# A change to a kernel

A Trainium2 kernel in Tile for eight cores. Each change is traced through the code before it is run; then its result is given, and at the end why.

## The inputs

From the reference program:

~~~python
kernel_name = 'mk_sandwich_d1_jaxref_r8_a1e629'
~~~

The reference program's inputs, by name, type and shape, before any split over the cores:

~~~text
L0_attn_x: bfloat16 [4, 256, 256]
L0_attn_Wq: bfloat16 [256, 256]
L0_attn_Wk: bfloat16 [256, 256]
L0_attn_Wv: bfloat16 [256, 256]
L0_attn_Wo: bfloat16 [256, 256]
L0_ffn_ln1_w: bfloat16 [256]
L0_ffn_ln2_w: bfloat16 [256]
L0_ffn_Wq: bfloat16 [256, 4096]
L0_ffn_Wk: bfloat16 [256, 512]
L0_ffn_Wv: bfloat16 [256, 512]
L0_ffn_Wo: bfloat16 [4096, 256]
L0_ffn_Wr: bfloat16 [256, 32]
L0_ffn_expert_bias: bfloat16 [32]
L0_ffn_Wg: bfloat16 [32, 256, 128]
L0_ffn_Wu: bfloat16 [32, 256, 128]
L0_ffn_Wd: bfloat16 [32, 128, 256]
L0_ffn_Wsg: bfloat16 [256, 128]
L0_ffn_Wsu: bfloat16 [256, 128]
L0_ffn_Wsd: bfloat16 [128, 256]
~~~

## The kernel

This version passes the check below.

~~~python
import math
import numpy as np
import concourse.bass as bass
from concourse import mybir
F32 = mybir.dt.float32
F16 = mybir.dt.float16
BF = mybir.dt.bfloat16
I32 = mybir.dt.int32
AF = mybir.ActivationFunctionType
ALU = mybir.AluOpType
AX = mybir.AxisListType
PE, ACT, DVE, POOL = (getattr(mybir.EngineType, n) for n in ("PE", "Activation", "DVE", "Pool"))
EPS = 1e-5
SHIFTB = 22.0
CAPB = 105.0
CLIP = 3.75
LNS = 2.0**-28
BIG = 1e4
SCA = 0.25
SCB = 1.0 / math.sqrt(128.0)
NEG = 1e30
def input_shard_spec():
    return {"L0_attn_x": (("core_a", "core_b"), None, None)}
def _tables():
    i = np.arange(128)
    tok = np.stack([2 * i, 2 * i + 1])
    keys = np.arange(256)
    inv = 1.0 / 10000.0 ** (np.arange(0, 128, 2, dtype=np.float64) / 128)
    ang = inv[:, None] * tok.reshape(-1)[None, :]
    cos, sin = np.cos(ang), np.sin(ang)
    kang = inv[:, None] * keys[None, :]
    kcos, ksin = np.cos(kang), np.sin(kang)
    rope = [
        np.concatenate([cos, cos]),
        np.concatenate([sin, sin]),
        np.concatenate([kcos, kcos]),
        np.concatenate([-ksin, ksin]),
        np.concatenate([ksin, ksin]),
        np.concatenate([kcos, -kcos]),
    ]
    qa, qb = tok[:, :64], tok[:, 64:]
    ka, kb = keys[:128], keys[128:]
    ma = (ka[:, None, None] <= qa[None]).astype(np.float64).reshape(128, 128)
    mb = (kb[:, None, None] <= qb[None]).astype(np.float64).reshape(128, 128)
    cen = np.eye(256) - 1.0 / 256
    cen = cen.reshape(2, 128, 256).transpose(1, 0, 2).reshape(128, 512)
    seen = np.stack([ma, np.ones_like(ma), mb], axis=1).reshape(128, 384) > 0
    first = np.concatenate([ma, mb, cen, np.where(seen, CAPB / SCB, -BIG)], axis=1).astype(np.float16)
    return first, np.concatenate(rope, axis=1).astype(np.float16)
def kernel(tc, ins, outs):
    nc = tc.nc
    V, S, G, T = nc.vector, nc.scalar, nc.gpsimd, nc.tensor
    out = outs[0]
    first_np, rope_np = _tables()
    first_d = nc.inline_tensor(first_np, "tabfirst")
    rope_d = nc.inline_tensor(rope_np, "tabrope")
    r = V.partition_id() % 2
    with (
        tc.sbuf_pool(name="w", bufs=1) as W,
        tc.sbuf_pool(name="tmp", bufs=2) as TMP,
        tc.manual_schedule(engines={PE, ACT, DVE, POOL}),
    ):
        S.preload_act_table_set("natural_log_exp_and_others")
        cache = {}
        def tl(name, shape, dt, tag=None):
            if name not in cache:
                kw = {"tag": tag} if tag else {}
                cache[name] = W.tile(shape, dt, name=name, **kw)
            return cache[name]
        x = tl("x", [128, 2, 256], BF)
        nc.sync.dma_start(out=x[:].rearrange("p t d -> p (t d)"), in_=ins["L0_attn_x"][0].rearrange("(i t) d -> i (t d)", t=2))
        wa = {}
        for n, eng in (("Wq", nc.scalar), ("Wk", nc.sync), ("Wv", nc.scalar), ("Wo", nc.sync)):
            wa[n] = tl("a" + n, [128, 2, 256], BF)
            eng.dma_start(out=wa[n][:], in_=ins["L0_attn_" + n].rearrange("(c p) i -> p c i", p=128))
        first = tl("first", [128, 1152], F16)
        nc.sync.dma_start(out=first[:], in_=first_d[:, :])
        maskA = first[:, 0:256]
        limitB = first[:, 768:1152].rearrange("p (a q) -> p a q", a=3)
        center = first[:, 256:768].rearrange("p (c n) -> p c n", c=2)
        wk = tl("wk", [128, 2, 512], BF)
        wks = tl("wks", [128, 2, 512], BF)
        wv = tl("wv", [128, 2, 512], BF)
        nc.sync.dma_start(out=wk[:], in_=ins["L0_ffn_Wk"].rearrange("(c p) n -> p c n", p=128))
        rope = tl("rope", [128, 1536], F16)
        nc.sync.dma_start(out=rope[:], in_=rope_d[:, :])
        cosq, sinq = rope[:, 0:256], rope[:, 256:512]
        ktab = rope[:, 512:1536].rearrange("p (a n) -> p a n", a=2)
        nc.sync.dma_start(out=wv[:], in_=ins["L0_ffn_Wv"].rearrange("(c p) n -> p c n", p=128))
        wq = tl("wq", [128, 2, 4096], BF)
        for i in range(4):
            nc.sync.dma_start(out=wq[:, :, i * 1024 : (i + 1) * 1024], in_=ins["L0_ffn_Wq"][:, i * 1024 : (i + 1) * 1024].rearrange("(c p) n -> p c n", p=128))
        wo = tl("wo", [128, 32, 256], BF)
        for i in range(4):
            nc.sync.dma_start(out=wo[:, i * 8 : (i + 1) * 8, :], in_=ins["L0_ffn_Wo"][i * 1024 : (i + 1) * 1024, :].rearrange("(h p) n -> p h n", p=128))
        wsg = tl("wsg", [128, 2, 128], BF)
        wsu = tl("wsu", [128, 2, 128], BF)
        wsd = tl("wsd", [128, 256], BF)
        nc.sync.dma_start(out=wsg[:], in_=ins["L0_ffn_Wsg"].rearrange("(p c) n -> p c n", c=2))
        nc.sync.dma_start(out=wsu[:], in_=ins["L0_ffn_Wsu"].rearrange("(p c) n -> p c n", c=2))
        wg, wu, wd = [], [], []
        for i in range(4):
            g_ = tl(f"wg{i}", [128, 8, 2, 128], BF)
            u_ = tl(f"wu{i}", [128, 8, 2, 128], BF)
            d_ = tl(f"wd{i}", [128, 8, 256], BF)
            nc.sync.dma_start(out=g_[:].rearrange("p e c i -> p e (c i)"), in_=ins["L0_ffn_Wg"][i * 8 : i * 8 + 8].rearrange("e (p c) i -> p e (c i)", c=2))
            nc.sync.dma_start(out=u_[:].rearrange("p e c i -> p e (c i)"), in_=ins["L0_ffn_Wu"][i * 8 : i * 8 + 8].rearrange("e (p c) i -> p e (c i)", c=2))
            if i == 0:
                nc.sync.dma_start(out=wsd[:], in_=ins["L0_ffn_Wsd"][:, :])
            nc.sync.dma_start(out=d_[:], in_=ins["L0_ffn_Wd"][i * 8 : i * 8 + 8].rearrange("e p n -> p e n"))
            wg.append(g_)
            wu.append(u_)
            wd.append(d_)
        wz = tl("wz", [128, 512], BF)
        V.memset(wz[:], 0.0)
        identb = tl("identb", [128, 128], BF)
        ident = tl("ident", [128, 128], F16)
        ones = tl("ones", [128, 128], BF)
        cst = tl("cst", [128, 8], F32)
        G.memset(identb[:], 1.0)
        G.affine_select(out=identb[:], in_=identb[:], pattern=[[1, 128]], base=0, channel_multiplier=-1, compare_op=ALU.is_equal, fill=0.0)
        G.tensor_copy(out=ident[:], in_=identb[:])
        identf = tl("identf", [128, 128], F32)
        for i, v in enumerate((EPS, -SHIFTB, math.log(LNS), EPS * EPS, 1e-30)):
            G.memset(cst[:, i : i + 1], v)
        eps_c, shift_c, lns_c, eps2_c, tiny_c = (cst[:, i : i + 1] for i in range(5))
        wT = {}
        for n in ("Wq", "Wk"):
            wT[n] = tl("T" + n, [128, 2, 16, 32], BF)
            G.memset(wT[n][:], 0.0)
        wop = tl("wop", [128, 2, 16, 32], BF)
        VA = tl("VA", [128, 2, 16, 32], F16)
        G.memset(wop[:], 0.0)
        G.tensor_copy(out=wop[:, :, :, 0:16], in_=wa["Wo"][:].rearrange("p o (h d) -> p o h d", d=16))
        G.memset(VA[:], 0.0)
        G.memset(ones[:], 1.0)
        ln1 = tl("ln1", [128, 2], BF)
        ln2 = tl("ln2", [128, 2], BF)
        ebias = tl("ebias", [128, 32], BF)
        wr = tl("wr", [128, 2, 32], BF)
        G.dma_start(out=ln1[:], in_=ins["L0_ffn_ln1_w"].rearrange("(c p) -> p c", p=128), allow_slow_non_contiguous=True)
        G.dma_start(out=ln2[:], in_=ins["L0_ffn_ln2_w"].rearrange("(p c) -> p c", c=2))
        G.dma_start(out=ebias[:], in_=ins["L0_ffn_expert_bias"][:].partition_broadcast(128))
        G.dma_start(out=wr[:], in_=ins["L0_ffn_Wr"].rearrange("(p c) n -> p c n", c=2))
        wks_v = wks[:].rearrange("p c (k s d) -> p (c k) s d", k=4, s=2)
        wk_v = wk[:].rearrange("p c (k s d) -> p (c k) s d", k=4, s=2)
        for s in range(2):
            G.tensor_copy(out=wks_v[:, :, s, :], in_=wk_v[:, :, 1 - s, :])
        ln1f = tl("ln1f", [128, 2], F32)
        ln2f = tl("ln2f", [128, 2], F32)
        ebf = tl("ebf", [128, 32], F32)
        cos_o = tl("cos_o", [128, 128], F16)
        sin_o = tl("sin_o", [128, 128], F16)
        limit_o = tl("limit_o", [128, 3, 64], F16)
        def own_tables():
            for dst, src in ((cos_o, cosq), (sin_o, sinq)):
                V.tensor_copy(out=dst[:].rearrange("p (o n) -> p o n", o=1), in_=src.rearrange("p (t n) -> p t n", t=2)[:, bass.ds(r, 1), :])
            V.tensor_copy(out=limit_o[:].rearrange("p a (o n) -> p a o n", o=1), in_=limitB.rearrange("p a (t n) -> p a t n", t=2)[:, :, bass.ds(r, 1), :])
        acc = tl("acc", [128, 2], F32)
        rB = tl("rB", [128, 32], F32)
        def rsqrt(dst, src, n, bias=eps_c, scale=1.0):
            lnv = TMP.tile([128, 2], F32, name="lnv")
            S.activation(lnv[:, 0:n], src, AF.Ln, bias=bias, scale=scale)
            S.activation(dst, lnv[:, 0:n], AF.Exp, scale=-0.5)
        def stats(src, mv):
            st = TMP.tile([128, 6], F32, name="bnst")
            V.bn_stats(out=st[:], in_=src)
            V.bn_aggr(out=mv, in_=st[:])
        onef = tl("onef", [128, 1], F32)
        G.memset(onef[:], 1.0)
        ok = tl("ok", [128, 6], F32)
        clip = tl("clip", [128, 512], F16)
        def clipped(c):
            qk = cache["QK"][:, c].rearrange("p a q -> p (a q)")
            sq = tl("clipq", [128, 512], F16)
            G.tensor_tensor(out=sq[:], in0=qk, in1=qk, op=ALU.mult)
            G.tensor_tensor(out=sq[:] if c else clip[:], in0=sq[:], in1=sq[:], op=ALU.mult)
            if c:
                G.tensor_tensor(out=clip[:], in0=clip[:], in1=sq[:], op=ALU.add)
        def in_range(part):
            okr = tl("okr", [128, 32], F32)
            if part == 0:
                V.tensor_reduce(ok[:, 4:5], clip[:], axis=AX.X, op=ALU.max)
            elif part == 1:
                V.tensor_scalar(ok[:, 4:5], ok[:, 4:5], CLIP**4 - 2.0, None, ALU.is_lt)
                V.tensor_scalar(okr[:], rB[:], math.exp(SHIFTB - CAPB + 1), None, ALU.is_gt)
                V.tensor_reduce(ok[:, 1:2], acc[:, 0:2], axis=AX.X, op=ALU.add)
            else:
                V.scalar_tensor_tensor(okr[:], rB[:], 1e36, okr[:], ALU.is_lt, ALU.mult, accum_out=ok[:, 0:1])
                V.scalar_tensor_tensor(ok[:, 3:4], ok[:, 1:2], 100.0, ok[:, 4:5], ALU.is_lt, ALU.mult)
                V.scalar_tensor_tensor(ok[:, 3:4], ok[:, 0:1], 32.0, ok[:, 3:4], ALU.is_ge, ALU.mult)
        def rows_in_range(PB):
            oki = tl("oki", [1, 1], I32)
            pk = PB.tile([1, 1], F32, name="pk", tag="b")
            T.matmul(pk[:], ok[:, 3:4], onef[:], start=True, stop=True)
            V.tensor_copy(out=oki[:], in_=pk[:])
            return oki
        def attention(safe, PO):
            scores_pool = tc.psum_pool(name="ps", bufs=2)
            PS = scores_pool.__enter__()
            def bank():
                return PO.tile([128, 512], F32, name="o", tag="o")
            def warm(n):
                ps = bank()
                for _ in range(n):
                    T.matmul(ps[:], wz[:, 0:128], wz[:], start=True, stop=True)
            dia = tl("dia", [128, 2, 128], F16)
            def diagonal(t, scale):
                V.tensor_scalar(dia[:, t, :], ident[:], scale, None, ALU.mult)
            def transposes(src, dst, evac):
                pt = [PO.tile([128, 256], F32, name="pt", tag="o") for _ in range(2)]
                for c in range(2):
                    for t in range(2):
                        T.matmul(pt[c][:].rearrange("p (i t) -> p t i", t=2)[:, t], src[:, t, c * 128 : c * 128 + 128], dia[:, t, :], start=True, stop=True)
                for c in range(2):
                    evac(c, dst[:, c, :], pt[c][:])
            def weight(n):
                pt = PO.tile([128, 2, 2, 128], BF, name="ptw", tag="o")
                for ic in range(2):
                    for oc in range(2):
                        T.transpose(pt[:, ic, oc, :], wa[n][:, oc, ic * 128 : ic * 128 + 128], identb[:])
                if n == "Wv":
                    wT[n] = tl("T" + n, [128, 2, 256], BF)
                    V.tensor_copy(out=wT[n][:], in_=pt[:].rearrange("p i o q -> p i (o q)"))
                else:
                    S.mul(wT[n][:, :, :, 0:16], pt[:].rearrange("p i o (h d) -> p i (o h) d", d=16), 0.5 if n == "Wq" else 2.0)
            mv = tl("mv0", [128, 2, 2], F32)
            rs = tl("rs0", [128, 2], F32)
            for t in range(2):
                stats(x[:, t, :], mv[:, t, :])
            rsqrt(rs[:], mv[:, :, 1], 2)
            h = tl("h", [128, 2, 256], F16)
            for t in range(2):
                V.tensor_scalar(h[:, t, :], x[:, t, :], mv[:, t, 0:1], None, ALU.subtract)
            if not safe:
                warm(5)
                weight("Wq")
                weight("Wk")
                warm(2)
            for t in range(2):
                diagonal(t, rs[:, t : t + 1])
            hT = tl("hT", [128, 2, 256], F16)
            transposes(h, hT, lambda c, o, i: (V.tensor_copy if c else S.copy)(out=o, in_=i))
            if not safe:
                weight("Wv")
            QK = tl("QK", [128, 4, 2, 256], F16)
            def qk(c):
                ps = bank()
                for i, n in enumerate(("Wq", "Wk")):
                    for ic in range(2):
                        rhs = hT[:, ic, :].rearrange("p (s f t) -> p s t f", s=2, t=2) if i == 0 else hT[:, ic, :]
                        T.matmul(ps[:, i * 256 : i * 256 + 256], wT[n][:, ic, 4 * c : 4 * c + 4, :].rearrange("p h d -> p (h d)"), rhs, start=ic == 0, stop=ic == 1)
                dst = QK[:, c].rearrange("p a q -> p (a q)")
                if safe:
                    S.copy(out=dst, in_=ps[:])
                else:
                    V.tensor_scalar(dst, ps[:], CLIP, -CLIP, ALU.min, ALU.max)
            def valuesA():
                pv = bank()
                for k in range(2):
                    for ic in range(2):
                        T.matmul(pv[:, k * 256 : k * 256 + 256], hT[:, ic, k * 128 : k * 128 + 128], wT["Wv"][:, ic, :], start=ic == 0, stop=ic == 1)
                V.tensor_copy(out=VA[:, :, :, 0:16], in_=pv[:].rearrange("p (k h d) -> p k h d", k=2, d=16))
            PA = tl("big", [128, 6144], F16)[:].bitcast(BF).rearrange("p (h q) -> p h q", h=16)
            if safe:
                bT = tl("bT", [128, 256], BF)
                V.tensor_scalar(bT[:], maskA, 0.5, -NEG, ALU.is_lt, ALU.mult)
                bQ = tl("bQ", [128, 2, 128], BF)
                pt = PO.tile([128, 2, 128], BF, name="ptb", tag="o")
                for s in range(2):
                    T.transpose(pt[:, s, :], bT[:, s * 128 : s * 128 + 128], identb[:])
                V.tensor_copy(out=bQ[:], in_=pt[:])
                nmx = tl("nmx", [128, 4], F32)
                nmb = tl("nmb", [128, 4], BF)
                dg = tl("dg", [128, 4, 128], BF)
            def neg_max(ps, col):
                V.tensor_reduce(nmx[:, col : col + 1], ps, axis=AX.X, op=ALU.max, negate=True)
                V.tensor_copy(out=nmb[:, col : col + 1], in_=nmx[:, col : col + 1])
                V.tensor_scalar(nmx[:, col : col + 1], nmb[:, col : col + 1], 1.0, None, ALU.mult)
                V.tensor_scalar(dg[:, col, :], identb[:], nmx[:, col : col + 1], None, ALU.mult)
            sA_ = {}
            def scoresA(hp):
                c, j0 = hp // 2, 2 * (hp % 2)
                ps = PS.tile([128, 2, 512], F32, name="s", tag="s")
                for i in range(2):
                    rows = slice(32 * (j0 + i), 32 * (j0 + i) + 16)
                    q, k = QK[rows, c, 0, :], QK[rows, c, 1, :]
                    if safe:
                        for s in range(2):
                            pm = bank()
                            T.matmul(pm[:, 0 : 128 * (s + 1)], q[:, s * 128 : s * 128 + 128], k[:, 0 : 128 * (s + 1)], start=True, stop=False, skip_group_check=True)
                            T.matmul(pm[:, s * 128 : s * 128 + 128], identb[:], bQ[:, s, :], start=False, stop=True, skip_group_check=True)
                            neg_max(pm[:, 0 : 128 * (s + 1)], 2 * i + s)
                    T.matmul(ps[:, i, 0:256], k[:, 0:128], q, start=True, stop=not safe, skip_group_check=True)
                    T.matmul(ps[:, i, 256:384], k[:, 128:256], q[:, 128:256], start=not safe, stop=not safe, skip_group_check=True)
                    if safe:
                        for s in range(2):
                            T.matmul(ps[:, i, s * 128 : s * 128 + 128], ones[:], dg[:, 2 * i + s, :], start=False, stop=False, skip_group_check=True)
                        T.matmul(ps[:, i, 256:384], ones[:], dg[:, 2 * i + 1, :], start=False, stop=False, skip_group_check=True)
                        T.matmul(ps[:, i, 0:128], identb[:], bT[:, 0:128], start=False, stop=False, skip_group_check=True)
                        T.matmul(ps[:, i, 256:384], identb[:], bT[:, 128:256], start=False, stop=True, skip_group_check=True)
                pa = PA[:, 2 * hp : 2 * hp + 2, :]
                sA_[hp] = (pa, ps)
            def expA(hp):
                pa, ps = sA_.pop(hp)
                S.activation(pa, ps[:, :, 0:384], AF.Exp, scale=SCA)
                if not safe:
                    diag = pa.rearrange("p h (a q) -> p h a q", a=3)[:, :, 0:3:2, :]
                    V.tensor_tensor(out=diag, in0=diag, in1=maskA.rearrange("p (a q) -> p a q", a=2).unsqueeze(1).to_broadcast([128, 2, 2, 128]), op=ALU.mult)
            oA, sA = [], []
            def avA(c):
                if c % 2 == 0:
                    oA.append(bank())
                    sA.append(PO.tile([128, 512], F32, name="sA", tag="pw", bufs=1) if c else bank())
                for dst, ls in ((sA[-1], None), (oA[-1], VA)):
                    o = dst[:, (c % 2) * 256 : (c % 2) * 256 + 256]
                    for k in range(2):
                        for j in range(4):
                            hd = 4 * c + j
                            lhs = ones[:, 0:32] if ls is None else VA[:, k, hd, :]
                            rows = slice(32 * j, 32 * j + 32)
                            if k == 0:
                                T.matmul(o[rows, :], lhs, PA[:, hd, 0:256], start=True, stop=False, skip_group_check=True)
                            else:
                                T.matmul(o[rows, 128:256], lhs, PA[:, hd, 256:384], start=False, stop=True, skip_group_check=True)
            OAT = tl("OAT", [128, 4, 256], F16)
            def normA(half):
                ln = TMP.tile([128, 512], F32, name="lnS", tag="f0")
                rb = TMP.tile([128, 512], F32, name="rb", tag="f1")
                S.activation(ln[:], sA[half][:], AF.Ln, bias=tiny_c, scale=LNS)
                S.activation(rb[:], ln[:], AF.Exp, scale=-1.0, bias=lns_c, accum_out=acc[:, half : half + 1])
                for i in range(2):
                    V.tensor_tensor(
                        out=OAT[:, 2 * half + i, :].rearrange("p (t s f) -> p s t f", t=2, s=2),
                        in0=oA[half][:, i * 256 : i * 256 + 256].rearrange("p (s t f) -> p s t f", t=2, s=2),
                        in1=rb[:, i * 256 : i * 256 + 256].rearrange("p (s t f) -> p s t f", t=2, s=2),
                        op=ALU.mult,
                    )
            def project_weight(c2):
                wT["Wo"] = tl("TWo", [128, 4, 256], F16)
                pw = PO.tile([128, 512], F32, name="pwo", tag="pw", bufs=1)
                for i in range(2):
                    c = 2 * c2 + i
                    for oc in range(2):
                        T.matmul(pw[:, i * 256 : i * 256 + 256], wop[:, oc, 4 * c : 4 * c + 4, :].rearrange("p h d -> p (h d)"), center[:, oc, :], start=oc == 0, stop=oc == 1)
                V.tensor_copy(out=wT["Wo"][:, 2 * c2 : 2 * c2 + 2, :].rearrange("p c n -> p (c n)"), in_=pw[:])
            qk(0)
            qk(1)
            xc = tl("xc", [128, 2, 256], F32)
            for t in range(2):
                V.tensor_scalar(xc[:, t, :], x[:, t, :], mv[:, t, 0:1], None, ALU.subtract)
            scoresA(0)
            scoresA(1)
            qk(2)
            expA(0)
            scoresA(2)
            qk(3)
            expA(1)
            scoresA(3)
            valuesA()
            if not safe:
                G.tensor_copy(out=identf[:], in_=identb[:])
                for c in range(3):
                    clipped(c)
                G.tensor_copy(out=ln1f[:], in_=ln1[:])
                G.tensor_copy(out=ln2f[:], in_=ln2[:])
                G.tensor_copy(out=ebf[:], in_=ebias[:])
                clipped(3)
            for hp in range(2, 8):
                expA(hp)
                if hp + 2 < 8:
                    scoresA(hp + 2)
                if not safe and hp in (2, 4):
                    project_weight(hp // 4)
                if hp % 2 == 1:
                    avA(hp // 2 - 1)
            if not safe:
                own_tables()
            normA(0)
            avA(3)
            normA(1)
            wo_ps = [bank(), bank()]
            for c2 in range(2):
                for t in range(2):
                    for c in (2 * c2, 2 * c2 + 1):
                        T.matmul(wo_ps[t][:, 0:256], OAT[:, c, t * 128 : t * 128 + 128], wT["Wo"][:, c, :], start=c == 0, stop=c == 3)
            if not safe:
                warm(9)
            sw1 = tl("sw1", [128, 4], F32)
            rs1 = tl("rs1", [128, 2], F32)
            ss1 = tl("ss1", [128, 4], F32)
            rs2 = tl("rs2", [128, 2], F32)
            xc1 = tl("xc1", [128, 2, 256], F16)
            def mean_square(t, src, dst):
                if t:
                    stats(src, dst[:, 1:3])
                else:
                    sq = TMP.tile([128, 256], F32, name="sqx", tag="f1")
                    S.activation(sq[:], src, AF.Square, scale=1.0 / 16, accum_out=dst[:, 0:1])
            for t in range(2):
                mean_square(t, wo_ps[t][:, 0:256], sw1)
            for t in range(2):
                rsqrt(rs1[:, t : t + 1], sw1[:, 2 * t : 2 * t + 1], 1)
                V.scalar_tensor_tensor(xc1[:, t, :], wo_ps[t][:, 0:256], rs1[:, t : t + 1], xc[:, t, :], ALU.mult, ALU.add)
            for t in range(2):
                mean_square(t, xc1[:, t, :], ss1)
            for t in range(2):
                rsqrt(rs2[:, t : t + 1], ss1[:, 2 * t : 2 * t + 1], 1, bias=eps2_c, scale=1.0 + EPS)
                diagonal(t, rs2[:, t : t + 1])
            hbT = tl("hbT", [128, 2, 256], F16)
            def evac_ln1(c, o, i):
                if c:
                    V.tensor_scalar(o, i, ln1f[:, c : c + 1], None, ALU.mult)
                else:
                    S.activation(o, i, AF.Copy, scale=ln1f[:, c : c + 1])
            transposes(xc1, hbT, evac_ln1)
            hbo = tl("hbo", [128, 2, 128], F16)
            V.tensor_copy(out=hbo[:].unsqueeze(3), in_=hbT[:].rearrange("p c (i t) -> p c i t", t=2)[:, :, :, bass.ds(r, 1)])
            def residuals():
                mo = tl("mo", [128, 1], F32)
                so = tl("so", [128, 1], F32)
                xco = tl("xco", [128, 256], F16)
                x1o = tl("x1o", [128, 256], F32)
                hso = tl("hso", [128, 256], F32)
                rso = tl("rso", [128, 1], F32)
                V.tensor_copy(out=mo[:], in_=mv[:, bass.ds(r, 1), 0])
                V.tensor_copy(out=so[:], in_=ss1[:].rearrange("p (t k) -> p t k", k=2)[:, bass.ds(r, 1), 0])
                V.tensor_copy(out=xco[:].rearrange("p (o n) -> p o n", o=1), in_=xc1[:, bass.ds(r, 1), :])
                rsqrt(rso[:], so[:], 1)
                G.tensor_scalar(hso[:], xco[:], rso[:], None, ALU.mult)
                G.tensor_scalar(x1o[:], xco[:], mo[:], None, ALU.add)
            KR = tl("KR", [128, 4, 2, 256], F16)
            VB = tl("VB", [128, 2, 4, 129], F16)
            if not safe:
                G.memset(VB[:, :, :, 128:129], 1.0)
            def keys(kv):
                ps = bank()
                for a, w in enumerate((wk, wks)):
                    for ic in range(2):
                        T.matmul(ps[:, a * 256 : a * 256 + 256], w[:, ic, kv * 128 : kv * 128 + 128], hbT[:, ic, :], start=ic == 0, stop=ic == 1)
                k16 = TMP.tile([128, 512], F16, name="k16", tag="t0")
                S.copy(out=k16[:], in_=ps[:])
                return k16
            def rotate(kv, k16):
                engs = (V, G if kv >= 2 else V)
                ms = [TMP.tile([128, 512], F16, name=f"m{a}", tag=f"t{1 + a}") for a in range(2)]
                for a, eng in enumerate(engs):
                    eng.tensor_tensor(out=ms[a][:], in0=k16[:], in1=ktab[:, a, :], op=ALU.mult)
                for a, eng in enumerate(engs):
                    eng.tensor_tensor(out=KR[:, kv, a, :], in0=ms[a][:, 0:256], in1=ms[a][:, 256:512], op=ALU.add)
            def values(k):
                ps = bank()
                for ic in range(2):
                    T.matmul(ps[:], hbT[:, ic, k * 128 : k * 128 + 128], wv[:, ic, :], start=ic == 0, stop=ic == 1)
                S.copy(out=VB[:, k, :, 0:128], in_=ps[:].rearrange("p (v d) -> p v d", v=4))
            QC = tl("big", [128, 6144], F16)[:, 0:4096].rearrange("p (g q) -> p g q", g=8)
            QS = tl("QS", [128, 8, 512], F16)
            def queries(g):
                ps = bank()
                for i in range(4):
                    hd = 4 * g + i
                    for ic in range(2):
                        T.matmul(ps[:, i * 128 : i * 128 + 128], wq[:, ic, hd * 128 : hd * 128 + 128], hbo[:, ic, :], start=ic == 0, stop=ic == 1)
                q16 = TMP.tile([128, 512], F16, name="q16", tag="f1")
                S.copy(out=q16[:], in_=ps[:])
                turn(G, QS, sin_o, g, q16)
                if g < 3:
                    turn(V, QC, cos_o, g, q16)
                else:
                    later.append((g, q16))
            def turn(eng, dst, tab, g, q16):
                eng.tensor_tensor(
                    out=dst[:, g, :].rearrange("p (h q) -> p h q", h=4),
                    in0=q16[:].rearrange("p (h q) -> p h q", h=4),
                    in1=tab[:].unsqueeze(1).to_broadcast([128, 4, 128]),
                    op=ALU.mult,
                )
            later = []
            if safe:
                bTo = tl("bTo", [128, 2, 64], BF)
                V.tensor_scalar(bTo[:], limit_o[:, 0:3:2, :], 0.0, -NEG, ALU.is_lt, ALU.mult)
                bF = tl("bF", [128, 2, 128], BF)
                V.memset(bF[:], 0.0)
                V.memset(bF[:, 1, 0:64], -NEG)
                V.tensor_copy(out=bF[:, 0, 0:64], in_=bTo[:, 0, :])
                V.tensor_copy(out=bF[:, 1, 64:128], in_=bTo[:, 1, :])
                bQo = tl("bQo", [128, 2, 128], BF)
                pt = PO.tile([128, 2, 128], BF, name="ptb", tag="o")
                for s in range(2):
                    T.transpose(pt[:, s, :], bF[:, s, :], identb[:])
                V.tensor_copy(out=bQo[:], in_=pt[:])
            OB = {}
            OBT = tl("OBT", [128, 32, 128], F16)
            st = {}
            PBt = [tl(f"pB{i}", [128, 4, 256], BF) for i in range(2)]
            if not safe:
                for i in range(2):
                    G.memset(PBt[i][:, :, 0:64], 0.0)
            def parts(g):
                return (slice(0, 2), slice(2, 4)) if g in (0, 7) else (slice(0, 4),)
            def scoresB(g):
                kv = g // 2
                qc, qs = QC[:, g, :], QS[:, g, :]
                half = lambda q: q.rearrange("p (h q) -> p h q", h=4)[:, :, 64:128]
                sa, sb = sa_t[g % 2][:], sb_t[:, 256 * (g % 2) : 256 * (g % 2) + 256]
                if safe:
                    for i in range(4):
                        pm = bank()
                        for a, q in enumerate((qc, qs)):
                            T.matmul(pm[:, 0:256], q[:, i * 128 : i * 128 + 128], KR[:, kv, a, :], start=a == 0, stop=False, skip_group_check=True)
                        T.matmul(pm[:, 0:256], identb[:], bQo[:].rearrange("p a k -> p (a k)"), start=False, stop=True, skip_group_check=True)
                        neg_max(pm[:, 0:256], i)
                T.matmul(sa, KR[:, kv, 0, 0:128], qc, start=True, stop=False, skip_group_check=True)
                T.matmul(sa, KR[:, kv, 1, 0:128], qs, start=False, stop=not safe, skip_group_check=True)
                T.matmul(sb, KR[:, kv, 0, 128:256], half(qc), start=True, stop=False, skip_group_check=True)
                T.matmul(sb, KR[:, kv, 1, 128:256], half(qs), start=False, stop=not safe, skip_group_check=True)
                if safe:
                    T.matmul(sa, ones[:], dg[:].rearrange("p h q -> p (h q)"), start=False, stop=False, skip_group_check=True)
                    T.matmul(sb, ones[:], dg[:, :, 64:128], start=False, stop=False, skip_group_check=True)
                    T.matmul(sa.rearrange("p (h q) -> p h q", h=4)[:, :, 0:64], identb[:], bTo[:, 0, :].unsqueeze(1).to_broadcast([128, 4, 64]), start=False, stop=True, skip_group_check=True)
                    T.matmul(sb, identb[:], bTo[:, 1, :].unsqueeze(1).to_broadcast([128, 4, 64]), start=False, stop=True, skip_group_check=True)
                sc = None
                if not safe:
                    sc = TMP.tile([128, 4, 192], F32, name="sc", tag="f0")
                    sah = sa.rearrange("p (h s q) -> p h s q", h=4, s=2)
                    sbh = sb.rearrange("p (h q) -> p h q", h=4)
                    for hs in parts(g):
                        n = hs.stop - hs.start
                        V.tensor_tensor(out=sc[:, hs, 64:192].rearrange("p h (s q) -> p h s q", s=2), in0=sah[:, hs], in1=limit_o[:, 0:2, :].unsqueeze(1).to_broadcast([128, n, 2, 64]), op=ALU.min)
                        V.tensor_tensor(out=sc[:, hs, 0:64], in0=sbh[:, hs], in1=limit_o[:, 2, :].unsqueeze(1).to_broadcast([128, n, 64]), op=ALU.min)
                st[g] = (sa, sb, sc)
            def expB(g):
                sa, sb, sc = st[g]
                p = PBt[g % 2]
                if safe:
                    S.activation(p[:, :, 128:256], sa.rearrange("p (h q) -> p h q", h=4), AF.Exp, scale=SCB)
                    S.activation(p[:, :, 64:128], sb.rearrange("p (h q) -> p h q", h=4), AF.Exp, scale=SCB)
                else:
                    for hs in parts(g):
                        S.activation(p[:, hs, 64:256], sc[:, hs, :], AF.Exp, scale=SCB, bias=shift_c)
                st[g] = p
            def avB(g):
                kv = g // 2
                p = st[g]
                po = bank()
                n = 3 if g < 7 else 2
                c0 = 256 * (g % 2) if g < 7 else 0
                oo = [b.rearrange("p (h d) -> p h d", d=129) for b in (po[:, 0 : 129 * n], o1_t[:, c0 : c0 + 129 * (4 - n)])]
                ov = [oo[i // n][:, i % n, :] for i in range(4)]
                for i, o in enumerate(ov):
                    for k in range(2):
                        T.matmul(o, p[:, i, 128 * (1 - k) : 128 * (2 - k)], VB[:, k, kv, :], start=i in (0, n) and k == 0, stop=k == 1, skip_group_check=True)
                st[g] = oo
            def normB(g):
                oo = st.pop(g)
                su = TMP.tile([128, 4], F32, name="su")
                n = 3 if g < 7 else 2
                pieces = (slice(0, n), slice(n, 4))
                for o, hs in zip(oo, pieces):
                    V.tensor_scalar(su[:, hs], o[:, :, 128], 1e-37, None, ALU.max)
                while later:
                    turn(V, QC, cos_o, *later.pop(0))
                V.reciprocal(rB[:, 4 * g : 4 * g + 4], su[:])
                OB[g] = ob = TMP.tile([128, 4, 128], F16, name="ob")
                for o, hs in list(zip(oo, pieces))[:: -1 if g < 7 else 1]:
                    k = hs.stop - hs.start
                    if k > 1 or g >= 4:
                        V.tensor_tensor(out=ob[:, hs, :], in0=o[:, :, 0:128], in1=rB[:, 4 * g + hs.start : 4 * g + hs.stop].unsqueeze(2).to_broadcast([128, k, 128]), op=ALU.mult)
                return oo[1][:, 0, 0:128]
            def norm_last(g, o):
                S.activation(OB[g][:, 3, :], o, AF.Copy, scale=rB[:, 4 * g + 3 : 4 * g + 4])
            def transB(g):
                pt = PO.tile([128, 512], F16, name="ptB", tag="o")
                for i in range(4):
                    T.transpose(pt[:, i * 128 : i * 128 + 128], OB[g][:, i, :], ident[:])
                return pt
            def evacB(g, pt):
                S.copy(out=OBT[:, 4 * g : 4 * g + 4, :].rearrange("p h q -> p (h q)"), in_=pt[:])
            pw = PO.tile([128, 512], F32, name="pw", tag="pw", bufs=1)[:, 0:256]
            def proj(g, heads=range(4)):
                for hd in [4 * g + i for i in heads]:
                    T.matmul(pw, OBT[:, hd, :], wo[:, hd, :], start=hd == 0, stop=hd == 31)
            scores_pool.__exit__(None, None, None)
            stack = tc.psum_pool(name="pq", bufs=1)
            PQ = stack.__enter__()
            sa_t = [PQ.tile([128, 512], F32, name=f"sa{i}") for i in range(2)]
            sb_t = PQ.tile([128, 512], F32, name="sb")
            o1_t = PQ.tile([128, 512], F32, name="o1")
            rotate(0, keys(0))
            queries(0)
            queries(1)
            k16 = keys(1)
            queries(2)
            values(0)
            scoresB(0)
            values(1)
            rotate(1, k16)
            scoresB(1)
            expB(0)
            for g in range(8):
                avB(g)
                if g == 0:
                    queries(3)
                if g >= 1:
                    pt = transB(g - 1)
                if g >= 2:
                    proj(g - 2)
                if g + 1 < 8:
                    expB(g + 1)
                o1 = normB(g)
                if g + 2 < 8:
                    scoresB(g + 2)
                if g >= 1:
                    evacB(g - 1, pt)
                if g < 4:
                    norm_last(g, o1)
                if g + 4 < 8:
                    queries(g + 4)
                if g in (0, 2):
                    rotate(2 + g // 2, keys(2 + g // 2))
                if g == 3:
                    residuals()
            for h0, copy in ((0, S.copy), (2, V.tensor_copy)):
                pt = PO.tile([128, 256], F16, name="ptB", tag="o")
                for i in range(2):
                    T.transpose(pt[:, i * 128 : i * 128 + 128], OB[7][:, h0 + i, :], ident[:])
                proj(6, range(h0, h0 + 2))
                copy(out=OBT[:, 28 + h0 : 30 + h0, :].rearrange("p h q -> p (h q)"), in_=pt[:])
            proj(7)
            x2 = tl("x2", [128, 256], F32)
            V.tensor_tensor(out=x2[:], in0=pw, in1=cache["hso"][:], op=ALU.add)
            stack.__exit__(None, None, None)
        def moe(safe, PG, PB, PY):
            x2 = cache["x2"]
            py = PY.tile([128, 512], F32, name="py")
            def warm(n):
                for _ in range(0 if safe else n):
                    T.matmul(py[:], wz[:, 0:128], wz[:], start=True, stop=True)
            sq = tl("sq", [128, 256], F32)
            ss = tl("ss", [128, 1], F32)
            V.scalar_tensor_tensor(sq[:], x2[:], 1.0 / 256, x2[:], ALU.mult, ALU.mult, accum_out=ss[:])
            rt = tl("rt", [128, 1], F32)
            rsqrt(rt[:], ss[:], 1)
            x2h = tl("x2h", [128, 2, 128], F16)
            V.tensor_copy(out=x2h[:], in_=x2[:].rearrange("p (m c) -> p c m", c=2))
            tt = tl("tt", [128, 2, 128], F16)
            V.tensor_scalar(tt[:], x2h[:], rt[:], None, ALU.mult)
            tT = tl("tT", [128, 2, 128], F16)
            warm(5)
            pt = PB.tile([128, 2, 128], F16, name="ptt", tag="b")
            for c in range(2):
                T.transpose(pt[:, c, :], tt[:, c, :], ident[:])
            for c in range(2):
                V.tensor_scalar(tT[:, c, :], pt[:, c, :], ln2f[:, c : c + 1], None, ALU.mult)
            if not safe:
                in_range(0)
            T.matmul(py[:, 0:256], identf[:], x2[:], start=True, stop=False, skip_group_check=True)
            pz = PB.tile([128, 32], F32, name="pz", tag="b")
            for c in range(2):
                T.matmul(pz[:], tT[:, c, :], wr[:, c, :], start=c == 0, stop=c == 1)
            gus, sls, acts = {}, {}, {}
            def gate_up(u):
                n = 1 if u is None else 4
                gus[u] = [PG.tile([128, 512], F32, name=f"g{gu}", tag=f"g{gu}") for gu in range(2)]
                for gu in range(2):
                    for i in range(n):
                        for c in range(2):
                            if u is None:
                                lhs = (wsg, wsu)[gu][:, c, :]
                            else:
                                e = 4 * u + i
                                lhs = (wg, wu)[gu][e // 8][:, e % 8, c, :]
                            T.matmul(gus[u][gu][:, i * 128 : i * 128 + 128], lhs, tT[:, c, :], start=c == 0, stop=c == 1)
            gate_up(None)
            gate_up(0)
            gate_up(1)
            sg = tl("sg", [128, 32], F32)
            S.activation(sg[:], pz[:], AF.Exp, scale=-1.0)
            V.tensor_scalar(sg[:], sg[:], 1.0, None, ALU.add)
            rr = tl("rr", [128, 32], F32)
            V.reciprocal(rr[:], sg[:])
            rbias = tl("rbias", [128, 32], F32)
            V.tensor_tensor(out=rbias[:], in0=rr[:], in1=ebf[:], op=ALU.add)
            m8 = tl("m8", [128, 8], F32)
            V.max(m8[:], rbias[:])
            wsel = tl("wsel", [128, 32], F32)
            wsum = tl("wsum", [128, 1], F32)
            V.scalar_tensor_tensor(wsel[:], rbias[:], m8[:, 7:8], rr[:], ALU.is_ge, ALU.mult, accum_out=wsum[:])
            winv = tl("winv", [128, 1], F32)
            V.reciprocal(winv[:], wsum[:])
            wn = tl("wn", [128, 32], F16)
            V.tensor_scalar(wn[:], wsel[:], winv[:], None, ALU.mult)
            wnT = tl("wnT", [32, 128], F16)
            WB = tl("big", [128, 6144], F16)[:, 0:4096].rearrange("p (g q) -> p g q", g=8)
            row = tl("QS", [128, 8, 512], F16)[0:1]
            ptw = PB.tile([32, 128], F16, name="ptw2", tag="b")
            T.transpose(ptw[:], wn[:], ident[:])
            if not safe:
                in_range(1)
            V.tensor_copy(out=wnT[:], in_=ptw[:])
            nc.sync.dma_start(out=row.rearrange("o g (i q) -> o (g i) q", i=4), in_=wnT[:])
            wbs = {u: WB[:, u, :] for u in range(1, 8)}
            def bcast(u):
                if u < 2:
                    pb = PB.tile([128, 512], F32, name="pb", tag="b")
                    for i in range(4):
                        T.matmul(pb[:, i * 128 : i * 128 + 128], ident[0:32, 4 * u + i : 4 * u + i + 1].to_broadcast([32, 128]), wnT[:], start=True, stop=True)
                    if u:
                        S.copy(out=WB[:, u, :], in_=pb[:])
                    else:
                        wbs[u] = pb
                else:
                    G.partition_broadcast(WB[:, u, :], row[:, u, :])
            def parts(u):
                return (slice(0, 128),) if u is None else (slice(0, 256), slice(256, 512)) if u in (0, 7) else (slice(0, 512),)
            def silu(u):
                sls[u] = sl = TMP.tile([128, 512], F16, name="sl", tag="t0")
                for part in parts(u):
                    S.activation(sl[:, part], gus[u][0][:, part], AF.Silu)
            def gated(u):
                up, sl = gus.pop(u)[1], sls.pop(u)
                acts[u] = act = TMP.tile([128, 512], BF, name="act", tag="t1")
                sw = sl if u is None else TMP.tile([128, 512], F16, name="sw", tag="t2")
                if u is not None:
                    for part in parts(u):
                        V.tensor_tensor(out=sw[:, part], in0=sl[:, part], in1=wbs[u][:, part], op=ALU.mult)
                for part in parts(u):
                    V.tensor_tensor(out=act[:, part], in0=up[:, part], in1=sw[:, part], op=ALU.mult)
            def down(u):
                act = acts.pop(u)
                for i in range(1 if u is None else 4):
                    rhs = wsd[:] if u is None else wd[(4 * u + i) // 8][:, (4 * u + i) % 8, :]
                    T.matmul(py[:, 0:256], act[:, i * 128 : i * 128 + 128], rhs, start=False, stop=u == 7 and i == 3, skip_group_check=True)
            silu(None)
            silu(0)
            bcast(0)
            gated(None)
            if not safe:
                in_range(2)
            gate_up(2)
            silu(1)
            bcast(1)
            for k in range(2, 8):
                bcast(k)
            found = None
            for k in range(1, 8):
                if k > 2:
                    gate_up(k)
                gated(k - 1)
                if k > 1:
                    silu(k)
                down(k - 2 if k > 1 else None)
                if not safe:
                    if k == 3:
                        found = rows_in_range(PB)
            gated(7)
            down(6)
            down(7)
            S.preload_act_table_set("abs_reciprocal_sqrt_and_small")
            y = tl("y", [128, 256], F32)
            stats(py[:, 0:256], mvy[:])
            S.activation(ry[:], mvy[:, 1:2], AF.Abs_reciprocal_sqrt, bias=eps_c)
            V.tensor_scalar(y[:], py[:, 0:256], mvy[:, 0:1], None, ALU.subtract)
            return found
        def layer(safe):
            with tc.psum_pool(name="po", bufs=3) as PO:
                attention(safe, PO)
            with tc.psum_pool(name="pg", bufs=3) as PG, tc.psum_pool(name="pb", bufs=1) as PB, tc.psum_pool(name="py", bufs=1) as PY:
                return moe(safe, PG, PB, PY)
        mine = tl("mine", [128, 256], BF)
        every = tl("every", [128, 8, 256], BF)
        mvy = tl("mvy", [128, 2], F32)
        ry = tl("ry", [128, 1], F32)
        def finish():
            V.scalar_tensor_tensor(mine[:], cache["y"][:], ry[:], cache["x1o"][:], ALU.mult, ALU.add)
        oki = layer(False)
        good = nc.values_load(oki[0:1, 0:1])
        with tc.If(good < 128, preferred_fallthrough_block=False) as cmp:
            layer(True)
            finish()
        with cmp.Else():
            finish()
        quarters = [slice(32 * i, 32 * i + 32) for i in range(4)]
        dst = out.rearrange("b (i t) d -> i b (t d)", t=2)
        with tc.collective(replica_groups=[list(range(8))], shared_outs=[every[:]], sems=4) as cc:
            for recv, rows in zip(cc.sems, quarters):
                cc.remote_dma_broadcast_einops(every[rows], mine[rows], remote_sem=recv, repeat="R p f -> S p R f")
            for recv, rows in zip(cc.sems, quarters):
                cc.wait_inc(recv, 16, acquire=[every[rows]])
        for rows, eng in zip(quarters, (nc.sync, nc.scalar) * 2):
            eng.dma_start(out=dst[rows], in_=every[rows].rearrange("p (b t) f -> p b (t f)", t=2))
~~~

## The check

Each version is built for the chip and then run in the instruction-level simulator with its race detector on. The run must end, and the outputs must be finite and agree with the reference within bounds. A version can fail by a data race, a semaphore race, a deadlock, NaN or inf, wrong values, a read of memory that it has not written, or a refusal by the build. The simulator fills memory that was never written with NaN and refuses most reads of bytes that still belong to an earlier tile. Tile gives a tile its slot at its first write; tiles of one tag take their slots in the order in which the code first writes them, while other ready work may be reordered; a deadlock over slots is found when the kernel is built.

## Change 1, to the kernel above

~~~diff
--- before.py
+++ after.py
@@ -628,6 +628,8 @@
                 copy(out=OBT[:, 28 + h0 : 30 + h0, :].rearrange("p h q -> p (h q)"), in_=pt[:])
             proj(7)
             x2 = tl("x2", [128, 256], F32)
+            x2h = tl("x2h", [128, 2, 128], F16)
+            V.tensor_tensor(out=x2h[:].rearrange("p c m -> p m c"), in0=pw.rearrange("p (m c) -> p m c", c=2), in1=cache["hso"][:].rearrange("p (m c) -> p m c", c=2), op=ALU.add)
             V.tensor_tensor(out=x2[:], in0=pw, in1=cache["hso"][:], op=ALU.add)
             stack.__exit__(None, None, None)
         def moe(safe, PG, PB, PY):
@@ -636,33 +638,40 @@
             def warm(n):
                 for _ in range(0 if safe else n):
                     T.matmul(py[:], wz[:, 0:128], wz[:], start=True, stop=True)
+            x2h = cache["x2h"]
             sq = tl("sq", [128, 256], F32)
             ss = tl("ss", [128, 1], F32)
-            V.scalar_tensor_tensor(sq[:], x2[:], 1.0 / 256, x2[:], ALU.mult, ALU.mult, accum_out=ss[:])
+            S.activation(sq[:], x2h[:].rearrange("p c m -> p (c m)"), AF.Square, scale=1.0 / 16, accum_out=ss[:])
             rt = tl("rt", [128, 1], F32)
+            nrt = tl("nrt", [128, 1], F32)
             rsqrt(rt[:], ss[:], 1)
-            x2h = tl("x2h", [128, 2, 128], F16)
-            V.tensor_copy(out=x2h[:], in_=x2[:].rearrange("p (m c) -> p c m", c=2))
-            tt = tl("tt", [128, 2, 128], F16)
-            V.tensor_scalar(tt[:], x2h[:], rt[:], None, ALU.mult)
+            traw = tl("traw", [128, 2, 128], F16)
             tT = tl("tT", [128, 2, 128], F16)
-            warm(5)
+            drt = tl("drt", [128, 128], F16)
+            warm(1)
             pt = PB.tile([128, 2, 128], F16, name="ptt", tag="b")
             for c in range(2):
-                T.transpose(pt[:, c, :], tt[:, c, :], ident[:])
+                T.transpose(pt[:, c, :], x2h[:, c, :], ident[:])
             for c in range(2):
-                V.tensor_scalar(tT[:, c, :], pt[:, c, :], ln2f[:, c : c + 1], None, ALU.mult)
-            if not safe:
-                in_range(0)
-            T.matmul(py[:, 0:256], identf[:], x2[:], start=True, stop=False, skip_group_check=True)
+                V.tensor_scalar(traw[:, c, :], pt[:, c, :], ln2f[:, c : c + 1], None, ALU.mult)
+            V.tensor_scalar(drt[:], ident[:], rt[:], None, ALU.mult)
+            V.tensor_scalar(nrt[:], rt[:], -1.0, None, ALU.mult)
+            warm(2)
             pz = PB.tile([128, 32], F32, name="pz", tag="b")
             for c in range(2):
-                T.matmul(pz[:], tT[:, c, :], wr[:, c, :], start=c == 0, stop=c == 1)
+                T.matmul(pz[:], traw[:, c, :], wr[:, c, :], start=c == 0, stop=c == 1)
+            ps2 = [PG.tile([128, 512], F32, name=f"g{c}", tag=f"g{c}") for c in range(2)]
+            for c in range(2):
+                T.matmul(ps2[c][:, 0:128], x2h[:, c, :], drt[:], start=True, stop=True)
+            for c in range(2):
+                V.tensor_scalar(tT[:, c, :], ps2[c][:, 0:128], ln2f[:, c : c + 1], None, ALU.mult)
+            T.matmul(py[:, 0:256], identf[:], x2[:], start=True, stop=False, skip_group_check=True)
             gus, sls, acts = {}, {}, {}
-            def gate_up(u):
+            def gate_up(u, halves=(0, 1)):
                 n = 1 if u is None else 4
-                gus[u] = [PG.tile([128, 512], F32, name=f"g{gu}", tag=f"g{gu}") for gu in range(2)]
-                for gu in range(2):
+                if 0 in halves:
+                    gus[u] = [PG.tile([128, 512], F32, name=f"g{gu}", tag=f"g{gu}") for gu in range(2)]
+                for gu in halves:
                     for i in range(n):
                         for c in range(2):
                             if u is None:
@@ -673,9 +682,9 @@
                             T.matmul(gus[u][gu][:, i * 128 : i * 128 + 128], lhs, tT[:, c, :], start=c == 0, stop=c == 1)
             gate_up(None)
             gate_up(0)
-            gate_up(1)
+            gate_up(1, (0,))
             sg = tl("sg", [128, 32], F32)
-            S.activation(sg[:], pz[:], AF.Exp, scale=-1.0)
+            S.activation(sg[:], pz[:], AF.Exp, scale=nrt[:])
             V.tensor_scalar(sg[:], sg[:], 1.0, None, ALU.add)
             rr = tl("rr", [128, 32], F32)
             V.reciprocal(rr[:], sg[:])
@@ -695,6 +704,7 @@
             row = tl("QS", [128, 8, 512], F16)[0:1]
             ptw = PB.tile([32, 128], F16, name="ptw2", tag="b")
             T.transpose(ptw[:], wn[:], ident[:])
+            gate_up(1, (1,))
             if not safe:
                 in_range(1)
             V.tensor_copy(out=wnT[:], in_=ptw[:])
~~~

### Trace

1. The diff, hunk by hunk.
- End of `attention`: a new tile `x2h` (F16, [128,2,128]) is written by a `V.tensor_tensor` from `pw` (PSUM) and `hso` (SBUF), ahead of the `x2` add.
- Head of `moe`: the sum of squares moves from VectorE on `x2` to a ScalarE `Square` on `x2h`. New tiles are `nrt`, `traw` and `drt`. `tt` goes, and `warm(5)` becomes `warm(1)` plus `warm(2)`.
- Middle of `moe`: the transposes take `x2h`; `traw` feeds `pz`; two `ps2` tiles (tags `g0`, `g1`) build `tT`. The lines `if not safe:` / `in_range(0)` are deleted. The `identf` matmul into `py` moves down.
- `gate_up` gains `halves`; unit 1 is issued as (0,) and later as (1,), after the `ptw` transpose. The sigmoid's `Exp` takes `scale=nrt[:]`.

2. `x2h` in `attention`. The output is viewed `"p c m -> p m c"`, shape [128,128,2], and both inputs are viewed `"p (m c) -> p m c"`, the same shape. Element (c,m) receives column 2m+c, as the old `tensor_copy` gave. `pw` is the only PSUM input of the instruction, and the output is F16 in SBUF, so it is legal. `hso` is created in `residuals()` at g == 3, long before. `moe` takes the tile by `cache["x2h"]`, written under that name. This closes.

3. Sum of squares. `scale=1.0 / 16` squares x/16, so the accumulator holds sum(x²)/256, the old quantity. `ss` is read next by `rsqrt`. `sq` is 256 wide and the input is flattened to 256. This closes with F16 rounding the only difference.

4. Does the unnormalised router path give the same logits? `traw` holds `x2h` transposed times `ln2f`; `pz` = x2h·ln2·Wr with the token on the partition. The `Exp` uses scale −rt per partition from `V.tensor_scalar(nrt[:], rt[:], -1.0, None, ALU.mult)`, so it computes exp(−rt·z), the old exp(−logit). `nrt` is written on VectorE before the `Exp` is issued on ScalarE, and Tile tracks the dependency. A per-partition [128,1] scale operand is allowed for an ACTIVATE, as the Trainium skill's ScalarE page states. The logits agree.

5. `tT`. `T.matmul(ps2[c][:, 0:128], x2h[:, c, :], drt[:], ...)` contracts over token p: out[m,q] = sum of x2h[p,c,m]·drt[p,q], and `drt` is `ident` scaled by `rt` per partition. The result is x2h[q,c,m]·rt[q], the transposed normalised row; the evacuation multiplies by `ln2f`. The values match the old `tT`.

6. Could the tags deadlock? PG has 3 slots each for `g0` and `g1` (6 banks), PB 1, PY 1: eight banks. First writes in order: ps2 slot 0, unit None slot 1, unit 0 slot 2, unit 1 slot 0, unit 2 slot 1. Unit 1 waits on the `tT` evacuations of `ps2`, which every `gate_up` needs anyway. Unit 2 waits for `gated(None)`, which the code issues earlier and which needs only units already computed. Unit 3 (k = 3) waits for `gated(0)` at k = 1; unit 7 reuses unit 4's slot, freed by `gated(4)` at k = 5. Tag `b`: `pt`, `pz`, `ptw`, `pb` each need the reader of the one before. `pz` is read by the `Exp`, whose inputs do not depend on the delayed half of unit 1. `T.transpose(ptw...)` precedes `gate_up(1, (1,))` on TensorE and depends only on `wn`. No cycle appears.

7. `py`. `warm(1)` and `warm(2)` write the bank with `start=True`; the later `identf` matmul also has `start=True` on columns 0:256, and all `down` calls follow it. The Trainium skill's PSUM page says that `first_mm` clears the bits over the bank, so the warm-up sums are overwritten. This closes.

8. The deleted `in_range(0)`. Who else writes column 4 of `ok`? Part 0 was `V.tensor_reduce(ok[:, 4:5], clip[:], axis=AX.X, op=ALU.max)`. Other uses of `ok`: part 1 starts with `V.tensor_scalar(ok[:, 4:5], ok[:, 4:5], CLIP**4 - 2.0, None, ALU.is_lt)`; part 1 also writes column 1; part 2 writes columns 0 and 3. The tile itself is `ok = tl("ok", [128, 6], F32)`, with no memset; the neighbouring `G.memset` is on `onef`. Does the diff call `in_range(0)` anywhere else? The added lines hold no such call, and the surviving calls are `in_range(1)` and `in_range(2)`.

9. Following it. In the fast layer (`layer(False)`), `in_range(1)` runs once, after `gate_up(1, (1,))`. Its first instruction reads `ok[:, 4:5]`, 4 bytes on each of 128 partitions, and it is also the first write to the tile. No earlier instruction produced those bytes, on any schedule. The reduced `clip` is now written by `clipped` and never read.

10. Might the read be harmless in value? Filled with NaN, the `is_lt` would probably give 0, `ok[:, 3:4]` would be 0, `good` would be below 128, and the safe layer would run and could still produce correct outputs. The read remains a read of bytes never written, which the check lists as a failure by itself. A finite final output does not remove it.

11. Weighing. The arithmetic, slots and PSUM use of the reordering hold. The one fault is certain and met in the first pass: the read of `ok[:, 4:5]` whose only producer was deleted. The forecast is a read of unwritten memory; a pass through the safe branch is the small remaining chance.

Verdict before the run: it reads memory that it has not written, or goes out of bounds (chance of passing: 5 in 100).

### Result

The version read memory that it had not written, or went out of bounds.

~~~text
concourse.bass_interp.WorkerFailure: Worker process crashed during simulation: 1 (exit code 1), 2 (exit code 1), 3 (exit code 1), 4 (exit code 1), 5 (exit code 1), 6 (exit code 1), 7 (exit code 1), 8 (exit code 1)
Worker 1 raised RuntimeError: Attempt to read data for sbuf tensor ok_209 (id: 56) accessed memory that's uninitialized
(The other workers' errors are in this exception's `raised`, and on stderr.)
~~~

## Trying a fix

Steps 8 and 9 found it: the message's `ok_209` is the [128, 6] tile `ok`, and its unwritten bytes are `ok[:, 4:5]`, read by `in_range(1)`. The repair must restore the `clip` maximum before that read; after the `tT` evacuations it delays none of them.

~~~diff
--- before.py
+++ after.py
@@ -666,4 +666,6 @@
             for c in range(2):
                 V.tensor_scalar(tT[:, c, :], ps2[c][:, 0:128], ln2f[:, c : c + 1], None, ALU.mult)
+            if not safe:
+                in_range(0)
             T.matmul(py[:, 0:256], identf[:], x2[:], start=True, stop=False, skip_group_check=True)
             gus, sls, acts = {}, {}, {}
~~~

The restored reduction writes all 128 rows of column 4 on VectorE before `in_range(1)` reads them, and its source `clip` is complete since the attention. It adds no tile and waits on no later instruction, so the three slots per gate tag still rotate. What remains is a fault hidden behind the early stop, chiefly the router's changed F16 rounding altering an expert choice, which seems small. Chance of passing: 91 in 100.

The patched version passed the check.

The run confirms that the restored reduction ends the unwritten read and that nothing hidden behind it fails this check; the patched version was not run on a chip. The patch cures the fault, since the clip test gets its data back. It keeps the whole rest of the change and takes back only the deletion: the reduction again stands on VectorE before the sigmoid's add. The surviving parts 1 and 2 need no further mending.

## Why change 1 failed

The deciding rule, that a read of bytes never written fails, comes from the check. Before the change, the call of `in_range(0)` in `moe` protected the column: it wrote it ahead of the in-place compare, in a tile that has no memset. By the code, a chip would let stale bytes decide the clip part of the guard, so out-of-range scores could miss the safe arm. Whether outputs for the test's inputs would be wrong was not run.

The trace in hindsight. Steps 8 and 9 decided it. Step 9 has one false phrase: `clip` is "written by `clipped` and never read". `clipped(1)`, `clipped(2)` and `clipped(3)` each read it as `in0=clip[:]` in their add; what disappeared is the one read outside `clipped`. The finding does not depend on it. Step 10 stays a guess as to the branch a NaN would select, since the run stopped at the read, but its claim that the read fails by itself is confirmed. The patched version keeps the new arithmetic and the split `gate_up(1, ...)`, which supports steps 2 to 7 in the simulator.

To carry over. When a reordering change deletes a call to a helper run in numbered parts, as `in_range` is here, list the tile columns that part writes and check that no remaining instruction reads one of them before something else has written it; an in-place update, such as the compare in `in_range(1)`, counts as a read.
